# A change to a kernel

A Trainium2 kernel in raw Bass. Each change is traced through the code before it is run; then its result is given, and at the end why.

## The inputs

From the reference program:

~~~python
kernel_name = 'mk_macaron_d2_jaxref_r8_f7df9a'
~~~

The reference program's inputs, by name, type and shape:

~~~text
L0_attn_x: float32 [2, 1024, 256]
L0_attn_ln1_g: float32 [256]
L0_attn_ln1_b: float32 [256]
L0_attn_ln2_g: float32 [256]
L0_attn_ln2_b: float32 [256]
L0_attn_tm_decay: float32 [256]
L0_attn_tm_first: float32 [256]
L0_attn_tm_mk: float32 [1, 1, 256]
L0_attn_tm_mv: float32 [1, 1, 256]
L0_attn_tm_mr: float32 [1, 1, 256]
L0_attn_Wk: float32 [256, 256]
L0_attn_Wv: float32 [256, 256]
L0_attn_Wr: float32 [256, 256]
L0_attn_Wo: float32 [256, 256]
L0_attn_cm_mk: float32 [1, 1, 256]
L0_attn_cm_mr: float32 [1, 1, 256]
L0_attn_Wkey: float32 [1024, 256]
L0_attn_Wval: float32 [256, 1024]
L0_attn_Wcr: float32 [256, 256]
L0_ffn_gate_w: float32 [256, 8]
L0_ffn_w_gate: float32 [8, 256, 176]
L0_ffn_w_up: float32 [8, 256, 176]
L0_ffn_w_down: float32 [8, 176, 256]
L0_ffn_sw_gate: float32 [256, 352]
L0_ffn_sw_up: float32 [256, 352]
L0_ffn_sw_down: float32 [352, 256]
L1_attn_W_in: float32 [768, 256]
L1_attn_b_in: float32 [768]
L1_attn_W_out: float32 [256, 256]
L1_attn_b_out: float32 [256]
L1_ffn_gate_w: float32 [256, 32]
L1_ffn_wg: float32 [32, 256, 96]
L1_ffn_wu: float32 [32, 256, 96]
L1_ffn_wd: float32 [32, 96, 256]
L1_ffn_sg: float32 [256, 192]
L1_ffn_su: float32 [256, 192]
L1_ffn_sd: float32 [192, 256]
~~~

## The kernel

This version passes the check below. Parts that the changes do not touch are left out, as marked.

~~~python
import math
from contextlib import ExitStack
import concourse.bass as bass
from concourse import mybir
F32 = mybir.dt.float32
F32R = mybir.dt.float32r
I32 = mybir.dt.int32
ACT = mybir.ActivationFunctionType
ALU = mybir.AluOpType
AX = mybir.AxisListType
P = 128
D = 256
KD = D // P
BATCH, SEQ = 2, 1024
NTOK = BATCH * SEQ
BT = 512
NB = NTOK // BT
NT = BT // P
TT = NTOK // P
ST = SEQ // P
EPS = 1e-5
BIG = 16384.0
ROUND = 8388608.0
# ... lines 24 to 29 stand in the diff
        self.part = width // parts
        self.down_at = 2 * KD * width
        self.EW = self.down_at + parts * D
        self.TILES = (NTOK * top + experts * (P - 1)) // P
        self.PAIRS = -(-self.TILES // 2)
        self.ROWS = 2 * self.PAIRS * P
        self.NG = NT * top
        self.early = [min(self.PAIRS, (top * (t + 1) + experts) // 2) for t in range(TT)]
    def tiles_in(self, i):
        return min(2, self.TILES - 2 * i)
LY = [Layer(8, 2, 176, 2), Layer(32, 6, 96, 1)]
LAYER = [LY[0], LY[0], LY[1], LY[1]]
PAIR0 = [0, LY[0].PAIRS, 2 * LY[0].PAIRS, 2 * LY[0].PAIRS + LY[1].PAIRS]
GATHER0 = [0, NB * LY[0].NG, 2 * NB * LY[0].NG, 2 * NB * LY[0].NG + NB * LY[1].NG]
SH0, SH1 = 3, 2
CW0 = 3 * D
H1 = LY[1].H
EWS = 4 * H1 + D
HID = 8
SQW = KD * D
# ... lines 50 to 53 left out
WCOL = {"k1": 0, "k1p": 1, "k2": 2, "q1": 3, "q1p": 4, "q2": 5, "v1": 6, "v2": 7}
TAKEN = {"k1": 1, "k1p": 2, "q1": 3, "q1p": 4, "rn": 5, "v1": 6, "v2": 7}
class Chunk:
    def __init__(self, i, kind, f, b, c, n, bank, group, prods):
        self.i, self.kind, self.f, self.b, self.c, self.bank, self.group = i, kind, f, b, c, bank, group
        self.first, self.last = c == 0, c == n - 1
        self.prods = prods
        self.H = H1 if kind == "s1" else P
# ... lines 62 to 64 left out
        first = len(table)
# ... lines 66 to 81 left out
CH, RUN = chunk_table()
# ... lines 83 to 87 left out
def program(nc, x_in, w0s, w0e, wsq, wa0, w1, wsh1, win, wout, gate0, gate1, vecs, rope, bcol, brow, ident_in, tri_in, cvec_in, xd, yd, out):
    place = [32 * -(-nc.sbuf_base // 32)]
    def sb(name, shape, dt, at=None):
        size = 4
        for n in shape[1:]:
            size *= n
        if at is None:
            at = place[0]
            place[0] += 32 * -(-size // 32)
        return nc.alloc_sbuf_tensor_at(name, shape, dt, offset=at)
    def area(at):
        upto = [at]
        def inside(name, shape, dt):
            n = 4 * math.prod(shape[1:])
            at = upto[0]
            upto[0] += 32 * -(-n // 32)
            return sb(name, shape, dt, at)
        return inside, upto
    with ExitStack() as ctx:
        def sem(name):
            return ctx.enter_context(nc.semaphore(name))
# ... lines 109 to 139 left out
        st6 = sb("st6", [P, NT, 6], F32)
        rs = sb("rs", [P, 4, TT], F32)
# ... lines 142 to 151 stand in the diff
        r1_at = place[0]
        W0E = sb("W0E", [P, LY[0].E, LY[0].EW], F32)
        tb_at = place[0]
        xd_in = sb("xd_in", [P, X_RING, 2, D], F32)
# ... lines 156 to 161 stand in the diff
        G = sb("G", [P, G_RING, D], F32)
# ... lines 163 to 201 stand in the diff
        ring_at = upto[0]
        ring = inside("XHr", [P, 2, KD, BT], F32R)
        X2 = [sb(f"X2_{b}", [P, KD, BT], F32, (ring_at, tb_at)[b // 2] + b % 2 * KD * BT * 4) for b in range(NB)]
        assert upto[0] <= r1_at
        inside, upto = area(r1_at)
# ... lines 207 to 211 left out
        BCOL = inside("BCOL", [P, 8], F32)
# ... lines 213 to 222 left out
        XH[3, 1] = inside("XH3_1", [P, 2, KD, BT], F32R)
        assert upto[0] <= tb_end, (upto[0], tb_end)
        X32 = G[:, 0:4, :].rearrange("p (k a) d -> p k (a d)", k=KD)
        inside, upto = area(r1_at)
# ... lines 227 to 233 left out
        XH[3, 0] = ring
        XH[3, 2] = sb("XH3_2", [P, 2, KD, BT], F32R, qt_at - 2 * KD * BT * 4)
        XH[3, 3] = sb("XH3_3", [P, 2, KD, BT], F32R, qt_at)
        ps = ctx.enter_context(nc.psum_tensor("ps", [P, 8, BT], F32))
        YB, A_BANK, B_BANK = 0, 4, 6
        ROUTE, TURN2 = 4, 5
        TX, TGU, THT, TY = 0, 1, 3, 7
# ... lines 241 to 248 left out
        def down_bank(f, q):
            if f < 2:
                return TY
            return A_BANK + 1 if twofold(f, q) and q % 2 else 3
        S_of = {"s0": S0, "c": S0, "s1": S1}
        HL_of = {"s0": HL0, "c": HL0, "s1": HL1}
        def halves(ch):
            if ch.kind == "s0":
                at = lambda part, a, n: W0S[:, (2 * ch.c + part) * CW0 + a:(2 * ch.c + part) * CW0 + a + n]
# ... lines 258 to 260 left out
            if ch.kind == "s1":
                at = lambda part, a, n, h=P: WS1[0:h, (2 * ch.c + part) * EWS + a:(2 * ch.c + part) * EWS + a + n]
# ... lines 263 to 265 left out
            at = lambda part, a, n: WH[:, (2 * ch.c + part) * SQW + a:(2 * ch.c + part) * SQW + a + n]
# ... lines 267 to 270 left out
        def col(name, k):
            return vec[:, VCOL[name] + k:VCOL[name] + k + 1]
# ... lines 273 to 275 left out
        x_landed = [sem(f"x_landed{b}") for b in range(NB)]
# ... lines 277 to 294 stand in the diff
                self.zed = sem("rt_zed")
                self.score = sem("rt_score")
                self.mask = sem("rt_mask")
                self.ranked = sem("rt_ranked")
                self.slots = sem("rt_slots")
                self.ecol = sem("rt_ecol")
                self.erow = sem("rt_erow")
                self.emap = sem("rt_emap")
                self.wt = sem("rt_wt")
        class ChunkSems:
            def __init__(self):
                self.gu = sem("ck_gu")
                self.silu = sem("ck_silu")
                self.prod = sem("ck_prod")
                self.hi = sem("ck_hi")
                self.lo = sem("ck_lo")
                self.down = sem("ck_down")
                self.sum = sem("ck_sum")
        class TileSems:
# ... lines 314 to 324 stand in the diff
                self.sent = [sem(f"tl_sent{i}") for i in range(Y_RING)]
        class Mix0Sems:
            def __init__(self):
                self.aff1 = sem("a0_aff1")
                self.aff2 = sem("a0_aff2")
                self.dl1 = sem("a0_dl1")
                self.dl2 = sem("a0_dl2")
                self.mk = sem("a0_mk")
                self.mr = sem("a0_mr")
                self.mv = sem("a0_mv")
                self.pk = sem("a0_pk")
                self.pr = sem("a0_pr")
                self.pv = sem("a0_pv")
                self.po = sem("a0_po")
                self.kw = sem("a0_kw")
                self.sg = sem("a0_sg")
                self.narg = sem("a0_narg")
                self.ex = sem("a0_ex")
                self.wm = sem("a0_wm")
                self.xa = sem("a0_xa")
                self.ckm = sem("a0_ckm")
                self.crm = sem("a0_crm")
                self.psr = sem("a0_psr")
                self.sr = sem("a0_sr")
                self.xx = sem("a0_xx")
                self.edge = [sem("a0_edge1"), sem("a0_edge2")]
        class AttnSems:
            def __init__(self):
                self.made = sem("at_made")
                self.taken = sem("at_taken")
                self.krot = sem("at_krot")
                self.k2 = sem("at_k2")
                self.squares = sem("at_squares")
                self.std = sem("at_std")
                self.qrot = sem("at_qrot")
                self.q2 = sem("at_q2")
                self.wo = sem("at_wo")
                self.y = sem("at_y")
                self.add = sem("at_add")
                self.rn = sem("at_rn")
# ... lines 365 to 372 left out
        RT, CK, TL, A0, A1 = RouteSems(), ChunkSems(), TileSems(), Mix0Sems(), AttnSems()
        pieces = [(w0s[c], W0S, 2 * c * CW0, CW0) for c in range(SH0)] + [(wa0[h], WH, 2 * h * SQW, SQW) for h in range(HID)]
        SPLIT0, SPLIT1 = SH0, SH0 + HID
# ... lines 376 to 385 left out
        def _(sp):
# ... lines 387 to 389 left out
            for b in range(NB):
                sp.dma_start(XT[:, tiles_of(b), :], x_blocks[b]).then_inc(x_landed[b], 16)
                if b == 0:
                    sp.dma_start(rest[:, 0, 0:KD * 8], gate0).then_inc(raw_in, 16)
                    sp.dma_start(val[:, 0:2, :].rearrange("p a e -> p (a e)"), gate1).then_inc(raw_in, 16)
                    sp.dma_start(val[:, 2:6, :].rearrange("p a e -> p (a e)"), tri_in).then_inc(raw_in, 16)
            for i in range(SPLIT0):
                src, _, _, n = pieces[i]
                sp.dma_start(stage[:, i, 0:n], src).then_inc(raw_landed[i], 16)
# ... lines 399 to 409 stand in the diff
                q0, q1 = PAIR0[f], PAIR0[f] + ly.PAIRS
                behind = 6 if f < 2 else 7
                def send(q):
                    sp.wait_ge(TL.y, q + 1)
                    m = ly.tiles_in(q - q0)
                    sp.dma_start(pairs_of(yd[f // 2])[q - q0][:, 0:m], yo[:, q % Y_RING, 0:m]).then_inc(TL.sent[q % Y_RING], 16)
# ... lines 416 to 426 left out
                for q in range(q1 - behind, q1):
# ... lines 428 to 440 stand in the diff
            def next_weights(i):
# ... lines 442 to 455 stand in the diff
                    for dst, src in ((WIN, win), (COS, rope[0]), (SIN, rope[1]), (WOUT, wout), (BCOL, bcol), (BROW, brow)):
                        sp.dma_start(dst[:], src).then_inc(att_in, 16)
            sp.wait_ge(F_NORM[2].lo, NB)
            tiles(2, attention_weights)
            sp.wait_ge(CK.sum, GROUP["s", 3, 3] + 1)
# ... lines 461 to 466 left out
        def _(pool):
            def split(i, raw, dst, start, n):
                nc.gpsimd.tensor_scalar(dst[:, start:start + n], raw, 1.0, 0.0, ALU.mult, ALU.add).then_inc(hi_split, 1)
                pool.wait_ge(hi_split, i + 1)
                nc.gpsimd.tensor_tensor(dst[:, start + n:start + 2 * n], raw, dst[:, start:start + n].bitcast(F32),
                                        ALU.subtract).then_inc(w_ready, 1)
            def shared_weights(i):
                _, dst, start, n = pieces[i]
# ... lines 475 to 481 left out
            def inverse_lead(b):
                pool.wait_ge(T1_NORM.var, b + 1)
                power(lead[:, 2:4, :].rearrange("p a t -> p (a t)"), lead[:, 0:2, :].rearrange("p a t -> p (a t)"),
                      2 * NT).then_inc(T1_NORM.inv, 1)
            def scatter_tile(f, t):
# ... lines 487 to 493 stand in the diff
                for k in range(ly.K):
                    nc.gpsimd.indirect_dma_start(xd[f // 2][:, :], bass.IndirectOffsetOnAxis(ap=slot_of[:, t, k:k + 1], axis=0),
# ... lines 496 to 499 left out
            def gather(f, t):
                ly = LAYER[f]
                sent_upto(pool, PAIR0[f] + ly.early[t])
                for m in range(t * ly.K, (t + 1) * ly.K):
                    _, k, n = gather_of(f, m)
# ... lines 505 to 514 left out
            inverse(F_NORM[0], 3)
# ... lines 516 to 526 stand in the diff
                gather(0, t)
                if t == 4:
                    inverse_lead(0)
                if t == 7:
                    pool.wait_ge(A0.aff1, 1)
# ... lines 532 to 537 stand in the diff
                    inverse(T2_NORM, b2)
                if 0 <= b1 < NB:
                    pool.wait_ge(A0.aff1, b1 + 1)
# ... lines 541 to 546 stand in the diff
                    pool.wait_ge(A0.aff2, b2 + 1)
# ... lines 548 to 551 left out
                    difference(b2, 1, A0.dl2)
# ... lines 553 to 565 stand in the diff
                    inverse(F_NORM[2], t // NT)
# ... lines 567 to 585 left out
        def _(pe):
            mm = nc.tensor.matmul
# ... lines 588 to 593 left out
            def logits(f, b, bank):
# ... lines 595 to 602 left out
            def rank(f, b, bank):
                E = LAYER[f].E
# ... lines 605 to 610 left out
                upto = ps[:, bank, NT * E:(2 * NT - 1) * E].rearrange("p (t e) -> p t e", t=NT - 1)
# ... lines 612 to 614 left out
                mm(ps[:, bank, (2 * NT - 1) * E:2 * NT * E], ones, half(E), start=False, stop=True).then_inc(RT.ranked, 1)
            def expert_row(f, bank):
                pe.wait_ge(RT.ecol, f + 1)
# ... lines 618 to 625 stand in the diff
                    if ch.first:
                        pe.wait_ge(w_ready, SPLIT0 if ch.kind == "s0" else SPLIT2)
                    pe.wait_ge(F_NORM[ch.f].lo, ch.b + 1)
# ... lines 629 to 634 left out
                gate, up, _ = halves(ch)
# ... lines 636 to 642 left out
            def down(ch):
# ... lines 644 to 668 left out
            expert = {}
            def next_experts(f, q):
# ... lines 671 to 673 left out
                for r in range(4):
                    expert[2 * q + r] = pe.snap(regs[g][r], min_val=0, max_val=(LAYER[f].E - 1) * LAYER[f].EW)
# ... lines 676 to 686 stand in the diff
                                                       xd_in[:, q % X_RING, a, k * P:(k + 1) * P], ident[:, :])
                    last.then_inc(TL.turned, 1)
# ... lines 689 to 694 stand in the diff
                            last = nc.tensor.transpose(ps[0:ly.part, hth, n * P:(n + 1) * P],
                                                       hid[:, q % 2, a, c * ly.part:(c + 1) * ly.part], ident[:, :])
                    last.then_inc(TL.hturned, 1)
                def up(q):
# ... lines 699 to 705 stand in the diff
                        next_experts(f, q)
# ... lines 707 to 715 stand in the diff
                def down_rows(q):
# ... lines 717 to 722 stand in the diff
                                      flat[0:ly.part, bass.ds(expert[2 * q + a] + ly.down_at + c * D, D)],
                                      start=(c == 0), stop=(c == ly.parts - 1))
                    last.then_inc(TL.down, 1)
# ... lines 726 to 752 left out
            def first_prepare():
# ... lines 754 to 758 left out
                def first_logits(b):
# ... lines 760 to 762 left out
                    E = LY[0].E
# ... lines 764 to 804 left out
            def route_logits(b):
                pe.wait_ge(F_NORM[2].hi, b + 1)
                E = LY[1].E
# ... lines 808 to 863 left out
            def mixing():
# ... lines 865 to 871 left out
                for s in range(1, STAGES):
# ... lines 873 to 875 left out
                    for j in range(max(8, len(chunks))):
# ... lines 877 to 913 left out
                        if j == 7 and t2:
                            if nn and t1:
                                pe.wait_ge(RT.zed, NB + n + 1)
                            else:
                                pe.wait_ge(A0.aff2, b2 + 1)
                            if rr:
                                pe.wait_ge(RT.slots, NB + r + 1)
                            to_rows(b2, WCR, M[2], A0.psr, A0.crm, B_BANK)
                        lagging(LAG)
                for d, ch in enumerate(DRAIN):
                    if d == SH0 + 1:
# ... lines 925 to 978 left out
            def logits_of(b):
                pe.wait_ge(F_NORM[3].hi, b + 1)
                E = LY[1].E
# ... lines 982 to 1053 left out
        def _(act):
# ... lines 1055 to 1058 left out
            def rows(norm, b, src):
                act.wait_ge(norm.scale, b + 1)
                for a in range(NT):
                    t = b * NT + a
                    fn(xnt[:, t, :], src[:, a, :], ACT.Identity, bias=rs[:, 2, t:t + 1], scale=rs[:, 1, t:t + 1]).then_inc(norm.rows, 1)
# ... lines 1064 to 1066 left out
            def score(f, b, bank):
                E = LAYER[f].E
# ... lines 1069 to 1079 left out
            def hidden(ch):
# ... lines 1081 to 1086 left out
                fn(HL_of[ch.kind][0:ch.H, 0, ch.i % 2, :], S_of[ch.kind][0:ch.H, ch.i % 2, :], ACT.Copy).then_inc(CK.hi, 1)
            def shared(f, b):
                chunks = RUN["s", f, b][0]
                for i, ch in enumerate(chunks):
                    silu(ch)
# ... lines 1092 to 1097 stand in the diff
                    rows(F_NORM[0], b, XT[:, tiles_of(b), :])
                def plain(b):
                    act.wait_ge(F_NORM[0].turned, b + 1)
                    fn(XP[b][:, :, :], ps[:, B_BANK:B_BANK + 2, :], ACT.Copy).then_inc(F_NORM[0].hi, 1)
# ... lines 1102 to 1124 left out
                for k in range(1, len(chunks)):
                    chunk(k)
                    if k == 1:
# ... lines 1128 to 1133 stand in the diff
            def route_plain(b):
                act.wait_ge(F_NORM[2].turned, b + 1)
                fn(X2[b][:, :, :], ps[:, TURN2:TURN2 + 2, :], ACT.Copy).then_inc(F_NORM[2].hi, 1)
            def route_split(b):
                act.wait_ge(F_NORM[2].hi, b + 1)
# ... lines 1139 to 1169 left out
            def tiles(f, beside=None, between=None):
                ly = LAYER[f]
                q0, q1 = PAIR0[f], PAIR0[f] + ly.PAIRS
                hth = THT if f < 2 else 2
                def turned(q):
                    act.wait_ge(TL.turned, q + 1)
# ... lines 1176 to 1188 stand in the diff
                        act.wait_ge(TL.hturned, q - 1)
                    m = ly.tiles_in(q - q0)
# ... lines 1191 to 1197 left out
                for q in range(q0, q1):
                    if q + 1 < q1:
                        turned(q + 1)
                    if f < 2:
                        if q > q0:
                            hturned(q - 1)
# ... lines 1204 to 1209 stand in the diff
                            hturned(q - 1)
# ... lines 1211 to 1216 stand in the diff
                    act.wait_ge(A0.xx, b - 1)
                for a in range(first, end):
                    t = b * NT + a
                    fn(XA[:, b % 2, a, :], XT[:, t, :], ACT.Identity, bias=lead[:, 4, a:a + 1], scale=lead[:, 2, a:a + 1])
                    fn(xnt[:, t, :], XT[:, t, :], ACT.Identity, bias=lead[:, 5, a:a + 1], scale=lead[:, 3, a:a + 1]).then_inc(T1_NORM.rows, 1)
            def affine(norm, b, which, gain, shift, bank, free, done):
# ... lines 1223 to 1230 left out
                for k in range(KD):
                    last = fn(Hb[which][:, k, 1:BT + 1], ps[:, bank + k, :], ACT.Identity, bias=col(shift, k), scale=col(gain, k))
                last.then_inc(done, 1)
            def first_values(b1):
# ... lines 1235 to 1249 stand in the diff
                if i == 15:
                    affine(T1_NORM, 0, 0, "ln1_g", "ln1_b", A_BANK, A0.mv, A0.aff1)
# ... lines 1252 to 1256 left out
            def mixing():
# ... lines 1258 to 1299 left out
                for d, ch in enumerate(DRAIN):
# ... lines 1301 to 1305 left out
                    if d == 2:
                        rows(F_NORM[1], NB - 1, XT[:, tiles_of(NB - 1), :])
                    if d == 3:
# ... lines 1309 to 1314 stand in the diff
                act.wait_ge(AT_NORM.turned, b + 1)
                if b >= 2:
                    A1.ready(act, b - 2, "v2")
                fn(XF[:, b % 2], ps[:, bank:bank + 2, :], ACT.Copy).then_inc(AT_NORM.hi, 1)
# ... lines 1319 to 1327 left out
            def keys(g):
                bank = lambda name: (len(SETS) * (g % 2) + SETS.index(name)) % 4
                col = lambda name: BCOL[:, WCOL[name]:WCOL[name] + 1]
# ... lines 1331 to 1355 left out
            def window():
# ... lines 1357 to 1385 left out
                for b in range(NB):
# ... lines 1387 to 1393 stand in the diff
            tiles(1, route_beside, route_between)
# ... lines 1395 to 1399 left out
        def _(dve):
            tt, ts, stt, copy = nc.vector.tensor_tensor, nc.vector.tensor_scalar, nc.vector.scalar_tensor_tensor, nc.vector.tensor_copy
            class Steps:
                def __init__(self):
                    self.n = 0
                def do(self, ins):
                    self.n += 1
                    ins.then_inc(dv, 1)
                def sync(self):
                    dve.wait_ge(dv, self.n)
# ... lines 1410 to 1448 left out
            def zed(f, b, bank):
                E = LAYER[f].E
# ... lines 1451 to 1495 left out
            def slots(f, b, bank):
                ly = LAYER[f]
                E = ly.E
# ... lines 1499 to 1574 left out
            def weight_pair(f, b, k):
                ly = LAYER[f]
                E, K = ly.E, ly.K
# ... lines 1578 to 1632 left out
            def tiles(f, per_pair, after, beside=None, ahead=None, between=None):
                ly = LAYER[f]
                q0, q1 = PAIR0[f], PAIR0[f] + ly.PAIRS
                lag = 1 if f < 2 else 2
                done = [0]
                def gated(q):
# ... lines 1639 to 1645 left out
                    tt(hid[:, q % 2, 0:m, 0:ly.H], hid[:, q % 2, 0:m, 0:ly.H], src, ALU.mult).then_inc(TL.hid, 1)
                def rows(q):
                    dve.wait_ge(TL.down, q + 1)
                    if q >= Y_RING:
# ... lines 1650 to 1662 stand in the diff
                    rounds = ly.K // 2
                    if f >= 2 and 2 <= q - q0 < 2 + NB * rounds:
                        n = q - q0 - 2
                        weight_pair(f, n // rounds, 2 * (n % rounds))
                    for _ in range(per_pair):
                        m = done[0]
                        if m < NB * ly.NG and q - q0 >= ly.early[m // ly.K] + after:
                            gathered(f, m)
# ... lines 1671 to 1678 stand in the diff
                def first_stats(b):
# ... lines 1680 to 1778 left out
            def keys_and_gates(b1):
# ... lines 1780 to 1785 left out
                mix(M[1], 0, "tm_mr").then_inc(A0.mr, 1)
            def values(b1):
                dve.wait_ge(A0.pk, b1 + 1)
# ... lines 1789 to 1804 stand in the diff
                stt(rows, ps[:, A_BANK:A_BANK + 2, :].rearrange("p a n -> p (a n)"), 0.5, rows, ALU.mult, ALU.add).then_inc(A0.xa, 1)
                dve.wait_ge(A0.xa, b1 + 1)
            def lead_in(i):
                if i == 11:
                    dve.wait_ge(g_used, GATHER0[0] + LY[0].NG)
                    lead_stats(0)
# ... lines 1811 to 1817 stand in the diff
                    lead_stats(1)
# ... lines 1819 to 1830 left out
            def mixing():
                stream, summed = [], []
                def finished(lag):
                    while len(summed) > lag:
                        ch = summed.pop(0)
                        if ch.last:
                            finish(ch)
# ... lines 1838 to 2071 left out
def expert_table(gate, up, down, ly):
    import numpy as np
    E, H = ly.E, ly.H
    gu = np.concatenate([gate, up], axis=2).reshape(E, KD, P, 2 * H).transpose(0, 2, 1, 3).reshape(E, P, KD * 2 * H)
# ... lines 2076 to 2092 left out
    w1 = np.ascontiguousarray(routed.reshape(E1 // 4, 4, P, EW1).transpose(0, 2, 1, 3).reshape(E1 // 4, P, 4 * EW1))
# ... lines 2094 to 2096 left out
    wsq = np.ascontiguousarray(np.concatenate([by_k(g(n).T) for n in ("Wk", "Wv", "Wr", "Wo", "Wcr")], axis=1))
    wa0 = np.ascontiguousarray(np.stack([np.concatenate([by_k(g("Wkey").T[:, cut(j)]), g("Wval").T[cut(j)]], axis=1) for j in range(HID)]))
    pair = np.arange(P) ^ 1
    first, second = np.arange(P), P + np.arange(P)
# ... lines 2101 to 2105 left out
    flat = lambda v: v.reshape(-1, P).T
# ... lines 2107 to 2123 left out
    xd = [nc.dram_tensor(f"xd{i}", (LY[i].ROWS, D), F32).ap() for i in range(2)]
    yd = [nc.dram_tensor(f"yd{i}", (LY[i].ROWS, D), F32).ap() for i in range(2)]
    program(nc, xd=xd, yd=yd, out=out, **aps)
    r = run_bass_kernel_spmd(nc, [arrays], core_ids=[0])
    return r.results[0]["out"].reshape(BATCH, SEQ, D)
~~~

## The check

Each version is built for the chip and then run in the instruction-level simulator with its race detector on. The run must end, and the outputs must be finite and agree with the reference within bounds. A version can fail by a data race, a semaphore race, a deadlock, NaN or inf, wrong values, a read of memory that it has not written, or a refusal by the build. The simulator fills memory that was never written with NaN and refuses most reads of bytes that still belong to an earlier tile.

## Change 1, to the kernel above

~~~diff
--- before.py
+++ after.py
@@ -24,6 +24,7 @@
 FAR = 4194304.0
 X_RING, Y_RING, G_RING = 4, 3, 8
 LAG = 2
+HALVED = (0, 1)
 class Layer:
     def __init__(self, experts, top, width, parts):
         self.E, self.K, self.H, self.parts = experts, top, width, parts
@@ -142,10 +143,13 @@
         lead = sb("lead", [P, 6, NT], F32)
         apart = sb("apart", [P, KD, 2], F32)
         XT = sb("XT", [P, TT, D], F32)
+        xnt_at = place[0]
         xnt = sb("xnt", [P, TT, D], F32)
         w_at = place[0]
         W0S = sb("W0S", [P, SH0 * 2 * CW0], F32R)
+        wsq_at = place[0]
         WSQ = sb("WSQ", [P, 5 * SQW], F32)
+        wh_at = place[0]
         WH = sb("WH", [P, HID * 2 * SQW], F32R)
         r2_at = place[0]
         place[0] += 38912
@@ -156,6 +160,7 @@
         xT = sb("xT", [P, 2, 2, KD, P], F32)
         s_at = place[0]
         hid = sb("hid", [P, 2, 2, LY[0].H], F32)
+        ht_at = place[0]
         hT = sb("hT", [P, 2, 4, P], F32)
         yo = sb("yo", [P, Y_RING, 2, D], F32)
         tb_end = place[0]
@@ -163,39 +168,51 @@
         assert place[0] <= nc.sbuf_usable_end, (place[0], nc.sbuf_usable_end)
         stage = sb("stage", [P, 3, CW0], F32, tb_at)
         xt_at = tb_at + 4 * X_RING * 2 * D
-        raw_wa = [sb("raw_wa0", [P, SQW], F32, tb_at + 4 * 3 * CW0)]
-        assert tb_at + 4 * (3 * CW0 + SQW) <= s_at
-        inside, upto = area(r2_at + NB * 4 * KD * BT * 2)
-        raw_wa += [inside(f"raw_wa{i}", [P, SQW], F32) for i in range(1, 4)]
-        assert upto[0] <= r1_at
-        raw_wa += [G[:, 2 * i:2 * i + 2, :].rearrange("p a d -> p (a d)") for i in range(4)]
+        hi_end = wh_at + 4 * LY[0].E * LY[0].EW
+        W0H = sb("W0H", [P, LY[0].E, LY[0].EW], F32R, wh_at)
+        W0L = sb("W0L", [P, LY[0].E, LY[0].EW], F32R, r1_at)
         inside, upto = area(s_at)
         S0 = inside("S0", [P, 2, BT], F32)
         HL0 = inside("HL0", [P, 2, 2, BT], F32R)
         assert upto[0] <= tb_end
         SR = sb("SR", [P, 2, NT, D], F32, tb_at)
         inside, upto = area(r2_at)
-        XA = inside("XA", [P, 2, NT, D], F32)
-        kw_at = upto[0]
         KW = inside("KW", [P, KD, BT], F32)
         Tm = inside("Tm", [P, KD, BT], F32)
+        xa_at = upto[0]
+        assert hi_end <= xa_at
+        XA = inside("XA", [P, 2, NT, D], F32)
+        sg_at = upto[0]
         SG = inside("SG", [P, KD, BT], F32)
         Hb = [inside("Hb0", [P, KD, BT + 1], F32)]
+        dl_at = upto[0]
         Dl = inside("Dl", [P, KD, BT], F32)
         M = [inside(f"M{i}", [P, KD, BT], F32) for i in range(2)] + [sb("M2", [P, KD, BT], F32, xt_at)]
         assert upto[0] <= r1_at, (upto[0], r1_at)
+        inside, upto = area(xnt_at + 2 * NT * D * 4)
+        KW0 = inside("KW0", [P, KD, BT], F32)
+        Tm0 = inside("Tm0", [P, KD, BT], F32)
+        assert upto[0] <= w_at
         XH, XP = {}, {}
         for b in range(NB):
             XH[0, b] = sb(f"XH0_{b}", [P, 2, KD, BT], F32R, r2_at + b * 8192)
             XP[b] = sb(f"XP{b}", [P, KD, BT], F32, r2_at + b * 8192 + 4096)
         inside, upto = area(r1_at)
         OPC = [inside(f"OPC{i}", [P, 2, KD, BT], F32R) for i in range(2)]
-        XH[1, 0] = inside("XH1_0", [P, 2, KD, BT], F32R)
-        XH[1, 1] = inside("XH1_1", [P, 2, KD, BT], F32R)
+        raw_wa = [inside(f"raw_wa{i}", [P, SQW], F32) for i in range(HID)]
         Hb.append(inside("Hb1", [P, KD, BT + 1], F32))
         assert upto[0] <= tb_at
-        XH[1, 2] = sb("XH1_2", [P, 2, KD, BT], F32R, kw_at)
-        XH[1, 3] = sb("XH1_3", [P, 2, KD, BT], F32R, r2_at)
+        XH[1, 0] = sb("XH1_0", [P, 2, KD, BT], F32R, tb_end)
+        XH[1, 1] = sb("XH1_1", [P, 2, KD, BT], F32R, sg_at)
+        XH[1, 2] = sb("XH1_2", [P, 2, KD, BT], F32R, xa_at)
+        XH[1, 3] = sb("XH1_3", [P, 2, KD, BT], F32R, dl_at)
+        halves_at = wh_at - 2 * 4 * 4 * KD * P
+        assert halves_at >= wsq_at and halves_at >= w_at + 2 * 4 * 4 * LY[1].EW
+        xTh = sb("xTh", [P, 2, 2, KD, P], F32R, xt_at)
+        hTh = sb("hTh", [P, 2, 4, P], F32R, ht_at)
+        xTl = [sb("xTl0", [P, 2, 2, KD, P], F32R, xa_at + 4 * NT * D), sb("xTl1", [P, 2, 2, KD, P], F32R, halves_at)]
+        hTl = [[sb("hTl0_0", [P, 4, P], F32R, hi_end), sb("hTl0_1", [P, 4, P], F32R, r1_at - 4 * 4 * P)],
+               [sb(f"hTl1_{i}", [P, 4, P], F32R, halves_at + 4096 + 2048 * i) for i in range(2)]]
         inside, upto = area(w_at)
         WE = inside("WE", [P, LY[1].E * LY[1].EW], F32)
         WS1 = inside("WS1", [P, SH1 * 2 * EWS], F32R)
@@ -277,18 +294,22 @@
         raw_landed = [sem(f"raw_landed{i}") for i in range(SH0)]
         wa_in, x_split = sem("wa_in"), sem("x_split")
         hi_split, w_ready = sem("hi_split"), sem("w_ready")
+        ew_hi, ew_lo = sem("ew_hi"), sem("ew_lo")
         w0e_in, wsq_in, w1_in, sh1_in, att_in = sem("w0e_in"), sem("wsq_in"), sem("w1_in"), sem("sh1_in"), sem("att_in")
-        filled = [sem("filled0"), sem("filled1")]
+        filled = sem("filled")
         scattered = [sem(f"scattered{f}") for f in range(4)]
         g_landed = [sem(f"g_landed{i}") for i in range(G_RING)]
         g_used, out_sent, dv = sem("g_used"), sem("out_sent"), sem("dv")
         class NormSems:
-            def __init__(self, name):
+            def __init__(self, name, parts=("hi", "lo")):
                 self.var, self.inv, self.scale = sem(name + "_var"), sem(name + "_inv"), sem(name + "_scale")
                 self.rows, self.turned = sem(name + "_rows"), sem(name + "_turned")
-                self.hi, self.lo = sem(name + "_hi"), sem(name + "_lo")
+                if "hi" in parts:
+                    self.hi = sem(name + "_hi")
+                if "lo" in parts:
+                    self.lo = sem(name + "_lo")
         F_NORM = [NormSems(f"nf{f}") for f in range(4)]
-        T1_NORM, T2_NORM, AT_NORM = NormSems("nt1"), NormSems("nt2"), NormSems("nat")
+        T1_NORM, T2_NORM, AT_NORM = NormSems("nt1", ()), NormSems("nt2"), NormSems("nat", ("hi",))
         class RouteSems:
             def __init__(self):
                 self.logits = sem("rt_logits")
@@ -314,11 +335,13 @@
             def __init__(self):
                 self.turned = sem("tl_turned")
                 self.xT = sem("tl_xT")
+                self.xlo = sem("tl_xlo")
                 self.gu = sem("tl_gu")
                 self.silu = sem("tl_silu")
                 self.hid = sem("tl_hid")
                 self.hturned = sem("tl_hturned")
                 self.hT = sem("tl_hT")
+                self.hlo = sem("tl_hlo")
                 self.down = sem("tl_down")
                 self.y = sem("tl_y")
                 self.landed = [sem(f"tl_landed{i}") for i in range(X_RING)]
@@ -399,11 +422,9 @@
             rows, left = NTOK, LY[0].ROWS
             while left:
                 n = min(rows, left)
-                sp.dma_start(xd[0][LY[0].ROWS - left:LY[0].ROWS - left + n], x_in[0:n]).then_inc(filled[0], 16)
+                sp.dma_start(xd[0][LY[0].ROWS - left:LY[0].ROWS - left + n], x_in[0:n]).then_inc(filled, 16)
                 left -= n
             sp.dma_start(W0E[:], w0e).then_inc(w0e_in, 16)
-            for i in range(SPLIT0, SPLIT1):
-                sp.dma_start(raw_wa[i - SPLIT0][:, :], pieces[i][0]).then_inc(wa_in, 16)
             sp.dma_start(WSQ[:], wsq).then_inc(wsq_in, 16)
             def tiles(f, between=None):
                 ly = LAYER[f]
@@ -428,13 +449,13 @@
                     send(q)
             sp.wait_ge(w_ready, SPLIT0)
             tiles(0)
+            sp.wait_ge(TL.down, PAIR0[1])
+            for i in range(SPLIT0, SPLIT1):
+                sp.dma_start(raw_wa[i - SPLIT0][:, :], pieces[i][0]).then_inc(wa_in, 16)
             sp.wait_ge(g_used, GATHER0[1])
             for r in range(LY[1].ROWS // NTOK):
-                sp.dma_start(xd[1][r * NTOK:(r + 1) * NTOK], x_in).then_inc(filled[1], 16)
+                sp.dma_start(xd[1][r * NTOK:(r + 1) * NTOK], x_in).then_inc(filled, 16)
             sp.wait_ge(CK.gu, RUN["c", 3][0][-1].i + 1)
-            sp.wait_ge(CK.gu, RUN["s", 1, 1][0][-1].i + 1)
-            sp.wait_ge(F_NORM[1].lo, 2)
-            sp.wait_ge(RT.logits, 4 + 2)
             sp.wait_ge(A0.crm, NB)
             sp.dma_start(W0E[:], w0e).then_inc(w0e_in, 16)
             sp.wait_ge(CK.sum, GROUP["c", 3] + 1)
@@ -442,14 +463,17 @@
                 if i == 1:
                     sp.wait_ge(CK.sum, GROUP["s", 1, 3] + 1)
                     sp.wait_ge(RT.logits, 4 + 4)
-                if i % 2 == 1 and i < 17:
-                    g = i // 2
-                    n = 4 * LY[1].EW
-                    sp.dma_start(WE[:, g * n:(g + 1) * n], w1[g]).then_inc(w1_in, 16)
+                if i in (1, 3, 5):
+                    expert_group((0, 1, 7)[i // 2])
+            def expert_group(g):
+                n = 4 * LY[1].EW
+                sp.dma_start(WE[:, g * n:(g + 1) * n], w1[g]).then_inc(w1_in, 16)
             tiles(1, next_weights)
             sp.wait_ge(TL.y, PAIR0[2])
             for c in range(SH1):
                 sp.dma_start(stage1[:, c, :], wsh1[c]).then_inc(sh1_in, 16)
+            for g in range(2, 7):
+                expert_group(g)
             def attention_weights(i):
                 if i == 3:
                     sp.wait_ge(CK.sum, GROUP["s", 2, 3] + 1)
@@ -487,7 +511,7 @@
                 ly = LAYER[f]
                 b = t // NT
                 if t == 0 and f % 2 == 0:
-                    pool.wait_ge(filled[f // 2], 16 * (-(-ly.ROWS // NTOK)))
+                    pool.wait_ge(filled, 16 * sum(-(-LY[l].ROWS // NTOK) for l in range(f // 2 + 1)))
                 if t % NT == 0:
                     pool.wait_ge(RT.slots, NB * f + b + 1)
                     pool.wait_ge(F_NORM[f].rows, NT * (b + 1))
@@ -516,11 +540,15 @@
             shared_weights(2)
             for b in range(NB):
                 scatter(0, b)
-            pool.wait_ge(wa_in, 16 * HID)
-            for i in range(SPLIT0, SPLIT1):
-                _, dst, start, n = pieces[i]
-                split(i, raw_wa[i - SPLIT0][:, :], dst, start, n)
-            pool.wait_ge(w_ready, SPLIT1)
+            def expert_low(l, e):
+                pool.wait_ge(ew_hi, LY[0].E * l + e + 1)
+                nc.gpsimd.tensor_tensor(W0L[:, e, :], W0E[:, e, :], W0H[:, e, :].bitcast(F32), ALU.subtract).then_inc(ew_lo, 1)
+            for e in range(LY[0].E):
+                expert_low(0, e)
+            def channel_weights(h):
+                pool.wait_ge(wa_in, 16 * HID)
+                _, dst, start, n = pieces[SPLIT0 + h]
+                split(SPLIT0 + h, raw_wa[h][:, :], dst, start, n)
             def difference(b, which, done):
                 nc.gpsimd.tensor_tensor(Dl[:, :, :], Hb[which][:, :, 1:BT + 1], Hb[which][:, :, 0:BT], ALU.subtract).then_inc(done, 1)
             for t in range(TT):
@@ -532,6 +560,8 @@
                     difference(0, 0, A0.dl1)
                 if t == 9:
                     inverse_lead(1)
+            for h in range(3):
+                channel_weights(h)
             for s in range(1, STAGES):
                 b1, b2, n, r = s, s - 1, s - 3, s - 4
                 if 0 <= b2 < NB:
@@ -541,6 +571,9 @@
                     if b1 >= 2:
                         pool.wait_ge(A0.crm, b1 - 1)
                     difference(b1, 0, A0.dl1)
+                if s == 1:
+                    channel_weights(3)
+                    channel_weights(4)
                 if 0 <= n < NB:
                     inverse(F_NORM[1], n)
                 if 0 <= b2 < NB:
@@ -553,13 +586,20 @@
                     pool.wait_ge(T2_NORM.rows, NT * (b2 + 1))
                     pool.wait_ge(A0.xa, b2 + 1)
                     nc.gpsimd.tensor_tensor(XT[:, tiles_of(b2), :], XT[:, tiles_of(b2), :], XA[:, b2 % 2], ALU.add).then_inc(A0.xx, 1)
+                if s == 1:
+                    for h in range(5, HID):
+                        channel_weights(h)
                 if b1 + 1 < NB:
                     inverse_lead(b1 + 1)
                 if 0 <= r < NB:
                     scatter(1, r)
             inverse(F_NORM[1], NB - 1)
+            for e in range(6):
+                expert_low(1, e)
             for b in range(STAGES - 4, NB):
                 scatter(1, b)
+            for e in range(6, LY[0].E):
+                expert_low(1, e)
             for t in range(10):
                 gather(1, t)
                 if t in (3, 7):
@@ -618,8 +658,8 @@
                 mm(ps[0:1, bank, 0:P], ecol[:, 13:14], ident[:, :], start=True, stop=True).then_inc(RT.erow, 1)
             def gate_up(ch, ahead):
                 if ch.kind == "c":
-                    if ch.first:
-                        pe.wait_ge(w_ready, SPLIT1)
+                    if ch.b == 0:
+                        pe.wait_ge(w_ready, SPLIT0 + ch.c + 1)
                     pe.wait_ge(T2_NORM.lo, ch.b + 1)
                     x = OPC[ch.b % 2]
                 else:
@@ -676,11 +716,15 @@
             def tiles(f, beside=None, ahead=None, between=None):
                 ly = LAYER[f]
                 q0, q1 = PAIR0[f], PAIR0[f] + ly.PAIRS
-                flat = W0E[:, :, :].rearrange("p e n -> p (e n)") if f < 2 else WE[:, :]
+                flat = WE[:, :]
+                whole = lambda w: w[:, :, :].rearrange("p e n -> p (e n)")
+                flat_hi, flat_lo = whole(W0H), whole(W0L)
                 hth = THT if f < 2 else 2
                 def turned(q):
                     pe.wait_ge(TL.landed[q % X_RING], 16 * (q // X_RING + 1))
                     pe.wait_ge(TL.xT, q)
+                    if f in HALVED:
+                        pe.wait_ge(TL.xlo, q)
                     for a in range(ly.tiles_in(q - q0)):
                         for k in range(KD):
                             last = nc.tensor.transpose(ps[:, TX, (2 * a + k) * P:(2 * a + k + 1) * P],
@@ -689,6 +733,8 @@
                 def hturned(q):
                     pe.wait_ge(TL.hid, q + 1)
                     pe.wait_ge(TL.hT, q)
+                    if f in HALVED:
+                        pe.wait_ge(TL.hlo, q)
                     for a in range(ly.tiles_in(q - q0)):
                         for c in range(ly.parts):
                             n = a * ly.parts + c
@@ -699,7 +745,7 @@
                     i = q - q0
                     if i == 0:
                         if f < 2:
-                            pe.wait_ge(w0e_in, 16 * (f + 1))
+                            pe.wait_ge(ew_lo, ly.E * (f + 1))
                         else:
                             pe.wait_ge(w1_in, 16 * 8)
                     if i % 2 == 0:
@@ -707,9 +753,20 @@
                     pe.wait_ge(TL.xT, q + 1)
                     pe.wait_ge(TL.hid, freed(f, q))
                     bank = up_bank(f, q)
+                    if f in HALVED:
+                        pe.wait_ge(TL.xlo, q + 1)
+                        for a in range(ly.tiles_in(i)):
+                            for k in range(KD):
+                                at = bass.ds(expert[2 * q + a] + k * 2 * ly.H, 2 * ly.H)
+                                dst = ps[:, bank + a, 0:2 * ly.H]
+                                mm(dst, xTh[:, q % 2, a, k, :], flat_hi[:, at], start=(k == 0), stop=False)
+                                mm(dst, xTh[:, q % 2, a, k, :], flat_lo[:, at], start=False, stop=False)
+                                last = mm(dst, xTl[f][:, q % 2, a, k, :], flat_hi[:, at], start=False, stop=(k == KD - 1))
+                        last.then_inc(TL.gu, 1)
+                        return
                     for a in range(ly.tiles_in(i)):
                         for k in range(KD):
-                            dst = ps[:, bank + a, 0:2 * ly.H] if f < 2 else ps[:, bank, a * 2 * ly.H:(a + 1) * 2 * ly.H]
+                            dst = ps[:, bank, a * 2 * ly.H:(a + 1) * 2 * ly.H]
                             last = mm(dst, xT[:, q % 2, a, k, :], flat[:, bass.ds(expert[2 * q + a] + k * 2 * ly.H, 2 * ly.H)],
                                       start=(k == 0), stop=(k == KD - 1))
                     last.then_inc(TL.gu, 1)
@@ -717,6 +774,17 @@
                     pe.wait_ge(TL.hT, q + 1)
                     pe.wait_ge(TL.y, freed(f, q))
                     ty = down_bank(f, q)
+                    if f in HALVED:
+                        pe.wait_ge(TL.hlo, q + 1)
+                        for a in range(ly.tiles_in(q - q0)):
+                            for c in range(ly.parts):
+                                at = bass.ds(expert[2 * q + a] + ly.down_at + c * D, D)
+                                dst, n = ps[:, ty, a * D:(a + 1) * D], a * ly.parts + c
+                                mm(dst, hTh[0:ly.part, q % 2, n, :], flat_hi[0:ly.part, at], start=(c == 0), stop=False)
+                                mm(dst, hTh[0:ly.part, q % 2, n, :], flat_lo[0:ly.part, at], start=False, stop=False)
+                                last = mm(dst, hTl[f][q % 2][0:ly.part, n, :], flat_hi[0:ly.part, at], start=False, stop=(c == ly.parts - 1))
+                        last.then_inc(TL.down, 1)
+                        return
                     for a in range(ly.tiles_in(q - q0)):
                         for c in range(ly.parts):
                             last = mm(ps[:, ty, a * D:(a + 1) * D], hT[0:ly.part, q % 2, a * ly.parts + c, :],
@@ -1092,6 +1160,14 @@
                     if i:
                         hidden(chunks[i - 1])
                 hidden(chunks[-1])
+            def expert_high(l, e):
+                if e == 0:
+                    act.wait_ge(w0e_in, 16 * (l + 1))
+                    if l == 1:
+                        act.wait_ge(CK.down, RUN["c", NB - 1][0][-1].i + 1)
+                if l == 0 and e == 6:
+                    act.wait_ge(CK.gu, RUN["s", 0, 0][0][-1].i + 1)
+                fn(W0H[:, e, :], W0E[:, e, :], ACT.Copy).then_inc(ew_hi, 1)
             def first_prepare():
                 chunks = [ch for b in range(NB) for ch in RUN["s", 0, b][0]]
                 def normed(b):
@@ -1128,6 +1204,8 @@
                         split_high(2)
                     if k == 4:
                         split_high(3)
+                    if 3 <= k < 3 + LY[0].E:
+                        expert_high(0, k - 3)
                 hidden(chunks[-1])
             def routed_rows(b):
                 rows(F_NORM[2], b, XT[:, tiles_of(b), :])
@@ -1176,13 +1254,21 @@
                     if q >= 2:
                         act.wait_ge(TL.gu, q - 1)
                     m = ly.tiles_in(q - q0)
-                    fn(xT[:, q % 2, 0:m].rearrange("p a k t -> p (a k t)"), ps[:, TX, 0:m * D], ACT.Copy).then_inc(TL.xT, 1)
+                    rows_at = xTh if f in HALVED else xT
+                    fn(rows_at[:, q % 2, 0:m].rearrange("p a k t -> p (a k t)"), ps[:, TX, 0:m * D], ACT.Copy).then_inc(TL.xT, 1)
                 def hturned(q):
                     act.wait_ge(TL.hturned, q + 1)
                     if q >= 2:
                         act.wait_ge(TL.down, q - 1)
                     n_h = ly.tiles_in(q - q0) * ly.parts * P
-                    fn(hT[0:ly.part, q % 2].rearrange("p a t -> p (a t)")[:, 0:n_h], ps[0:ly.part, hth, 0:n_h], ACT.Copy).then_inc(TL.hT, 1)
+                    rows_at = hTh if f in HALVED else hT
+                    fn(rows_at[0:ly.part, q % 2].rearrange("p a t -> p (a t)")[:, 0:n_h], ps[0:ly.part, hth, 0:n_h], ACT.Copy).then_inc(TL.hT, 1)
+                def finished(q):
+                    act.wait_ge(TL.down, q + 1)
+                    if q >= Y_RING:
+                        act.wait_ge(TL.sent[q % Y_RING], 16 * (q // Y_RING))
+                    m = ly.tiles_in(q - q0)
+                    fn(yo[:, q % Y_RING, 0:m].rearrange("p a d -> p (a d)"), ps[:, down_bank(f, q), 0:m * D], ACT.Copy).then_inc(TL.y, 1)
                 def gate(q):
                     act.wait_ge(TL.gu, q + 1)
                     if q >= 2:
@@ -1204,6 +1290,8 @@
                         if between:
                             between(q - q0)
                         gate(q)
+                        if q > q0:
+                            finished(q - 1)
                     else:
                         gate(q)
                         if q > q0:
@@ -1211,6 +1299,8 @@
                     if beside:
                         beside(q - q0)
                 hturned(q1 - 1)
+                if f in HALVED:
+                    finished(q1 - 1)
             def lead_rows(b, first=0, end=NT):
                 act.wait_ge(T1_NORM.scale, b + 1)
                 if b >= 2:
@@ -1235,15 +1325,17 @@
                 act.wait_ge(A0.pk, b1 + 1)
                 if b1:
                     act.wait_ge(A0.wm, b1)
+                kw = KW if b1 else KW0
                 for k in range(KD):
-                    last = fn(KW[:, k, :], ps[:, A_BANK + k, :], ACT.Identity, bias=col("tm_first", k))
+                    last = fn(kw[:, k, :], ps[:, A_BANK + k, :], ACT.Identity, bias=col("tm_first", k))
                 last.then_inc(A0.kw, 1)
             def powers(b1):
                 act.wait_ge(A0.pr, b1 + 1)
                 fn(SG[:, :, :], ps[:, A_BANK:A_BANK + 2, :], ACT.Tanh, scale=0.5).then_inc(A0.sg, 1)
                 act.wait_ge(A0.narg, b1 + 1)
-                fn(KW[:, :, :], Tm[:, :, :], ACT.Exp, scale=-1.0)
-                fn(Tm[:, :, :], Tm[:, :, :], ACT.Exp).then_inc(A0.ex, 1)
+                kw, tm = (KW, Tm) if b1 else (KW0, Tm0)
+                fn(kw[:, :, :], tm[:, :, :], ACT.Exp, scale=-1.0)
+                fn(tm[:, :, :], tm[:, :, :], ACT.Exp).then_inc(A0.ex, 1)
             def lead_in(i):
                 if i in (13, 14):
                     lead_rows(0, 2 * (i - 13), 2 * (i - 12))
@@ -1309,6 +1401,8 @@
                         high(1, NB - 1, A_BANK)
                     if d == 5:
                         score(1, NB - 1, A_BANK)
+                    if 3 <= d < 3 + LY[0].E:
+                        expert_high(1, d - 3)
                 for ch in stream:
                     hidden(ch)
             def flipped(b, bank):
@@ -1387,7 +1481,6 @@
                     shared(3, b)
             act.wait_ge(consts_ready, 1)
             first_prepare()
-            act.wait_ge(w_ready, SPLIT0 + 1)
             tiles(0, lead_in)
             lead_out()
             mixing()
@@ -1650,13 +1743,34 @@
                         dve.wait_ge(TL.sent[q % Y_RING], 16 * (q // Y_RING))
                     m = ly.tiles_in(q - q0)
                     copy(yo[:, q % Y_RING, 0:m].rearrange("p a d -> p (a d)"), ps[:, down_bank(f, q), 0:m * D]).then_inc(TL.y, 1)
+                def x_low(q):
+                    dve.wait_ge(TL.xT, q + 1)
+                    if q >= 2:
+                        dve.wait_ge(TL.gu, q - 1)
+                    m = ly.tiles_in(q - q0)
+                    flat = lambda v: v[:, q % 2, 0:m].rearrange("p a k t -> p (a k t)")
+                    tt(flat(xTl[f]), ps[:, TX, 0:m * D], flat(xTh).bitcast(F32), ALU.subtract).then_inc(TL.xlo, 1)
+                def h_low(q):
+                    dve.wait_ge(TL.hT, q + 1)
+                    if q >= 2:
+                        dve.wait_ge(TL.down, q - 1)
+                    n = ly.tiles_in(q - q0) * ly.parts
+                    flat = lambda v: v[0:ly.part, 0:n, :].rearrange("p a t -> p (a t)")
+                    tt(flat(hTl[f][q % 2]), ps[0:ly.part, THT, 0:n * P], flat(hTh[:, q % 2]).bitcast(F32), ALU.subtract).then_inc(TL.hlo, 1)
+                if f in HALVED:
+                    x_low(q0)
                 for q in range(q0, q1):
+                    if f in HALVED:
+                        if q + 1 < q1:
+                            x_low(q + 1)
+                        if q > q0:
+                            h_low(q - 1)
                     if ahead:
                         ahead(q - q0)
                     gated(q)
                     if between:
                         between(q - q0)
-                    if q >= q0 + lag:
+                    if f not in HALVED and q >= q0 + lag:
                         rows(q - lag)
                     if f < 2 and q - q0 < NB:
                         weights(f, q - q0)
@@ -1671,8 +1785,11 @@
                             done[0] += 1
                     if beside:
                         beside(q - q0)
-                for q in range(q1 - lag, q1):
-                    rows(q)
+                if f in HALVED:
+                    h_low(q1 - 1)
+                else:
+                    for q in range(q1 - lag, q1):
+                        rows(q)
                 return done[0]
             def first_prepare():
                 chunks = [ch for b in range(NB) for ch in RUN["s", 0, b][0]]
@@ -1789,16 +1906,18 @@
                 mix(M[0], 0, "tm_mv").then_inc(A0.mv, 1)
             def exponents(b1):
                 dve.wait_ge(A0.kw, b1 + 1)
-                stt(Tm[:, :, :], KW[:, :, :], -1e38, KW[:, :, :], ALU.max, ALU.subtract).then_inc(A0.narg, 1)
+                kw, tm = (KW, Tm) if b1 else (KW0, Tm0)
+                stt(tm[:, :, :], kw[:, :, :], -1e38, kw[:, :, :], ALU.max, ALU.subtract).then_inc(A0.narg, 1)
             def weighed(b1):
                 dve.wait_ge(A0.pv, b1 + 1)
                 dve.wait_ge(A0.ex, b1 + 1)
-                st.do(tt(KW[:, :, :], KW[:, :, :], ps[:, A_BANK:A_BANK + 2, :], ALU.mult))
-                st.sync()
-                st.do(tt(KW[:, :, :], KW[:, :, :], Tm[:, :, :], ALU.mult))
+                kw, tm = (KW, Tm) if b1 else (KW0, Tm0)
+                st.do(tt(kw[:, :, :], kw[:, :, :], ps[:, A_BANK:A_BANK + 2, :], ALU.mult))
+                st.sync()
+                st.do(tt(kw[:, :, :], kw[:, :, :], tm[:, :, :], ALU.mult))
                 st.sync()
                 dve.wait_ge(A0.pr, b1 + 1)
-                stt(M[1][:, :, :], SG[:, :, :], 1.0, KW[:, :, :], ALU.add, ALU.mult).then_inc(A0.wm, 1)
+                stt(M[1][:, :, :], SG[:, :, :], 1.0, kw[:, :, :], ALU.add, ALU.mult).then_inc(A0.wm, 1)
             def attended(b1):
                 rows = XA[:, b1 % 2].rearrange("p a d -> p (a d)")
                 dve.wait_ge(A0.po, b1 + 1)
@@ -1811,7 +1930,6 @@
                 if i == 12:
                     lead_offsets(0)
                 if i == 16:
-                    dve.wait_ge(w_ready, SPLIT1)
                     keys_and_gates(0)
                 if i == 17:
                     dve.wait_ge(g_used, GATHER0[0] + 2 * LY[0].NG)
~~~

### Trace

1. The hunks, in order.
   - `HALVED = (0, 1)`; the address marks `xnt_at`, `wsq_at`, `wh_at`, `ht_at`.
   - Layout: `W0H` at `wh_at`, `W0L` at `r1_at`; KW and Tm move ahead of XA; new `KW0`, `Tm0` in xnt; `raw_wa` and `XH[1, 0]`, `XH[1, 1]`, `XH[1, 3]` move; new `xTh`, `hTh`, `xTl`, `hTl`.
   - Semaphores: `ew_hi`, `ew_lo`, `xlo`, `hlo` added; `filled` merged; unused norm semaphores dropped.
   - SP: `raw_wa` loads after `tiles(0)`; three waits dropped; WE groups reordered.
   - Pool: `expert_low`, `channel_weights`, merged `filled` wait.
   - PE: three-product matmuls, and per-chunk `w_ready` waits.
   - ACT: `expert_high`, `finished`, and KW0/Tm0 for block 0; one `w_ready` wait dropped.
   - DVE: `x_low`, `h_low`; rows leave DVE for f < 2; KW0/Tm0; one `w_ready` wait dropped.

2. Sizes and semaphore count. EW of layer 0 is 2·2·176 + 2·256 = 1216, so W0E, W0H and W0L are 8·1216·4 = 38912 bytes each. W0S is 18432, WSQ 10240, WH 32768, so `wh_at = w_at + 28672`, `r2_at = w_at + 61440`, `r1_at = r2_at + 38912`. The semaphores lose four (one `filled`, two of T1, one of AT) and gain four. The printed uses of T1_NORM and AT_NORM do not name a dropped one.

3. `filled`. Layer 0 has 39 tiles, 20 pairs, 5120 rows, hence 3 fills; layer 1 has 16384 rows, hence 8. The waits are 48 and 176. Could xd[1] fills feed the wait for 48? They follow `sp.wait_ge(g_used, GATHER0[1])`, which cannot be met before layer 0 is scattered. Closed.

4. `W0L` lies on `W0E`. `expert_low` writes `W0L[:, e, :]` from `W0E[:, e, :]` at the same addresses, elementwise, after `ew_hi`. PE waits `ew_lo` for all eight experts. The second W0E load follows layer 0's use: the `raw_wa` loads already wait `TL.down` at 20. The three dropped waits guarded XH[1, 0] and XH[1, 1], which have left this area. Closed.

5. `W0H` runs to `hi_end = r2_at + 6144`. Expert 6 occupies wh_at + 29184 to 34048 and is the first to enter r2, where XH0_0 lives. `expert_high` at `e == 6` waits `CK.gu` for the last chunk of block 0, so those hi/lo reads are over. ACT reaches it at k = 9, well after block 0's three chunks, so no cycle appears. Afterwards WH is written over W0H only after `wa_in`, whose loads follow `TL.down` 20. Closed.

6. KW0 and Tm0 take xnt bytes 8192 to 16384, the rows of blocks 2 and 3. Could lead_rows(2) overwrite them early? It waits `A0.xx` at 1; that add waits `A0.xa`, issued by DVE after `weighed(0)`. KW for block 1 is written by ACT after `tiles(0)`, whose last `finished` waits `TL.down`. Closed.

7. The r2 area now, offset from r2_at: KW 0, Tm 4096, XA 8192 (8192 bytes), SG 16384, Hb0 20480. Hb0 is 2·513·4 = 4104 bytes, rounded to 4128, so Dl starts at 24608, M0 at 28704, M1 at 32800, and M1 ends at 36896. The printed assertion only asks for 36896 ≤ 38912.

8. `hTl[0]`. Slot 0 is at `hi_end`, 6144 to 8192, inside Tm's second half, free in layer 0 since block 0 uses Tm0. Slot 1 is at `r1_at - 4 * 4 * P`, which is 38912 − 2048 = 36864, running to 38912. Only 2016 bytes remain free after M1. Question: do 36864 to 36896 belong to both? Yes: the last 32 bytes of M1, `M[1][:, 1, 504:512]`, are the first 8 floats of `hTl0_1`, in partitions 0 to 87 that the down product uses.

9. Are both live together? DVE `lead_in` at `i == 16` calls `keys_and_gates(0)`, which holds `mix(M[1], 0, "tm_mr").then_inc(A0.mr, 1)`. Layer 0 has q = 0 to 19. At q = 16 DVE first runs `h_low(15)`, writing `hTl[0][1]` and raising `TL.hlo` to 16. PE's `down_rows(15)` then waits `TL.hlo` 16 and reads `hTl[f][q % 2][0:ly.part, n, :]`, with n = 0 covering the shared bytes. DVE writes M1 in that same trip.

10. Could some wait hold DVE until down(15) ends? `gated(16)` needs ACT's gate of pair 16. ACT's order is `gate(q)` and then `finished(q - 1)`, so gate(16) does not wait for down(15). The next DVE wait for it is in `h_low(17)`, `dve.wait_ge(TL.down, q - 1)`, at q = 18. Pool's `difference(0, 0, A0.dl1)` follows gather(0, 7), which needs early[7] = 12 pairs sent. ACT's affine for block 0 runs at i = 15. The printed lines give no edge from down(15) to the M1 write. The dropped wait on `w_ready` at SPLIT1 concerned Pool's splits of `raw_wa` into WH and would not supply one.

11. The reverse direction is also exposed. `h_low(17)`, at q = 18, and `h_low(19)`, after the loop, write into M1's tail. Their waits are `TL.hT` and `TL.down`, which say nothing directly of PE's receptance matmul on M1. The PE order of that matmul is left out, so this part stays possible rather than certain. Different engines have no mutual order without a semaphore, as the Trainium skill's architecture page states.

12. Remaining places. `xTl0` is XA's second half (12288 to 16384); whether `lead_rows(1)` can run inside `tiles(0)` stands in omitted lines. `xTl1` and `hTl1` occupy w_at + 20480 to 28672; WE groups 0 and 1 end at 20480, and group 7 is r2_at + 10240 to 20480, beyond W0H. Groups 2 to 6 wait `TL.y` at PAIR0[2]. The new matmul outputs are 352 and 256 columns, within one bank, and each accumulation has one start. `x_low` and `h_low` take one PSUM and one SBUF input, which VectorE may do.

13. `x_low(q + 1)` precedes `gated(q)`, and `h_low(q - 1)` needs ACT's `hturned(q - 1)`, which ACT runs before `gate(q)`. These printed waits show no cycle.

14. Weighing. The certain fault is the 32-byte overlap of M1 with `hTl0_1`, live on both sides from trip 16 of layer 0, with no edge between PE's read of pair 15 and DVE's write. The race detector should report it before any output is compared. The forecast is a data race in SBUF.

Verdict before the run: it fails with a data race (chance of passing: 6 in 100).

### Result

The version failed with a data race.

~~~text
RaceCondition: Single-core race (core 0)
WRITE(M1_111) without proper synchronization with prior op READ(hTl0_1_143) which is PE instruction #916, but this WRITE is only synchronized with PE instructions through #913.
Prior Instruction I-5334 :  PE Matmult out=[dt.float32@ps_set+3584:[[4096, 128], [1, 256]]] in=[dt.float32r@W0H_99_set:R[PE_tmp_5328][[9728, 88], [1, 256]], dt.float32r@hTl0_1_143_set:[[512, 88], [1, 128]]] start_tensor_calc=False stop_tensor_calc=False tile_size=(128, 128) tile_position=(0, 0) 
Current Instruction I-20581 : DVE TensorScalarPtr out=[dt.float32@M1_111_set+512:[[1024, 128], [1, 512]]] in=[dt.float32@Dl_109_set+512:[[1024, 128], [1, 512]], dt.float32@vec_53_set+15:[[20, 128], [1, 1]], dt.float32@Hb0_108_set+513:[[1026, 128], [1, 512]]] op0=AluOpType.mult reverse0=False op1=AluOpType.add reverse1=False apply_transpose=False is_tensor_scalar_addr=False is_scalar_tensor_tensor=True is_tensor_tensor_scan=False negate_second_output=False  update:S[a0_mr]++1
~~~

## Trying a fix

Steps 7 to 10 found this fault: PE instruction #916 reads hTl0_1_143, while the DVE write to M1_111 through a0_mr knows PE only up to #913. A repair must supply 32 more bytes, since an extra wait would leave step 11's reverse overwrite.

~~~diff
--- before.py
+++ after.py
@@ -153,5 +153,5 @@
         WH = sb("WH", [P, HID * 2 * SQW], F32R)
         r2_at = place[0]
-        place[0] += 38912
+        place[0] += 38912 + 32
         r1_at = place[0]
         W0E = sb("W0E", [P, LY[0].E, LY[0].EW], F32)
@@ -189,5 +189,5 @@
         Dl = inside("Dl", [P, KD, BT], F32)
         M = [inside(f"M{i}", [P, KD, BT], F32) for i in range(2)] + [sb("M2", [P, KD, BT], F32, xt_at)]
-        assert upto[0] <= r1_at, (upto[0], r1_at)
+        assert upto[0] <= r1_at - 4 * 4 * P, (upto[0], r1_at)
         inside, upto = area(xnt_at + 2 * NT * D * 4)
         KW0 = inside("KW0", [P, KD, BT], F32)
~~~

The second slot of hTl[0] now starts at offset 36896, exactly where M1 ends, and the assertion keeps it so. Every later buffer moves by 32 bytes; the total may exceed nc.sbuf_usable_end, since the omitted allocations hide the slack. A race between xTl0 and the second half of XA, if lead_rows(1) runs inside tiles(0), may also show. Both risks are moderate, so a pass is somewhat more likely than not. Chance of passing: 64 in 100.

The patched version passed the check.

The pass confirms that `hTl0_1` no longer meets M1 and that the 32 bytes fitted; the patched version was not run on a chip. It cures the fault and gives up 32 bytes of SBUF. "must supply 32 more bytes" is too strong: another free place would also do. "would leave step 11's reverse overwrite" treats as certain what step 11, over left-out PE lines, called possible. `hi_end <= xa_at` still omits the 2048 bytes of `hTl0_0`, which just fit.

## Why change 1 failed

The Trainium skill's architecture page gives the deciding rule: engines are ordered only by semaphores, and unsynchronised access to the same memory is a real hazard. Before the change the down product read `hT`, outside this region, and neither M1 nor the bytes past it held an operand of it, so no order was needed between that product and the M1 write. A chip could read wrong low halves (not run).

The trace in hindsight. The forecast of the trace was right, and steps 7 to 10 decided it. Step 10 is false in "The next DVE wait for it is in `h_low(17)`": at q = 17, `x_low(18)` waits `TL.xT` at 19, which ACT raises after `finished(15)` and its `TL.down` wait at 16. That is still after the write in trip 16. The result settles the missing edge, which step 10 claimed for printed lines only. Step 11's reverse hazard rested on PE lines left out; the patched version removes that overlap, so no run tested it. Step 12 left `xTl0` against `lead_rows(1)` open; that layout relative to `r2_at` is unchanged in the patched version, and its pass is the only evidence.

To carry over. When a scratch buffer is placed by subtracting from the end of a shared region, add up every buffer laid out from the other end, padding included, and compare the ends. An assertion against the region's limit does not see a second buffer placed there by address. Where two buffers share bytes, the last use of those bytes through one must be ordered before the first write of them through the other, in each direction that occurs; an instruction that reads the one and writes the other elementwise at the same addresses, as in `expert_low`, is the exception.
